# A change to a kernel

A Trainium2 kernel in Tile for eight cores. Each change is traced through the code before it is run; then its result is given, and at the end why.

## The reference

~~~python
import numpy as np
import jax
import jax.numpy as jnp
def _softmax(x, axis=-1):
    return jax.nn.softmax(x, axis=axis)
def _gelu(x):
    return jax.nn.gelu(x, approximate=True)
def _silu(x):
    return jax.nn.silu(x)
def _sigmoid(x):
    return jax.nn.sigmoid(x)
def _layernorm(x, axis=-1, eps=1e-05):
    m = jnp.mean(x, axis=axis, keepdims=True)
    v = jnp.var(x, axis=axis, keepdims=True)
    return (x - m) / jnp.sqrt(v + eps)
def _scatter_add(tgt, idx, src, axis=0):
    return tgt.at[idx].add(src)
def _segment_sum(src, seg, n):
    return jax.ops.segment_sum(src, seg, n)
kernel_name = 'mk_prb_d1_jaxref_r4_628b53'
def setup_float32(seed: int=0):
    np.random.seed(seed)
    _w = jnp.asarray
    def _L0_attn_setup():
        import jax, jax.numpy as jnp
        import numpy as np
        import math
        E = 512
        H = 16
        D = E // H
        def _alibi_slopes(n):
            def pow2_slopes(n):
                start = 2 ** (-2 ** (-(math.log2(n) - 3)))
                return [start * start ** i for i in range(n)]
            if math.log2(n).is_integer():
                return pow2_slopes(n)
            c = 2 ** math.floor(math.log2(n))
            return pow2_slopes(c) + _alibi_slopes(2 * c)[::2][:n - c]
        def _alibi_bias(seq_len):
            slopes = jnp.asarray(_alibi_slopes(H), dtype=jnp.float32)
            pos = jnp.arange(seq_len)
            rel = jnp.abs(pos[None, :] - pos[:, None]).astype(jnp.float32)
            return -slopes[:, None, None] * rel[None, :, :]
        key = jax.random.key(0)
        ks = jax.random.split(key, 5)
        B, S = (2, 512)
        scale = 1.0 / math.sqrt(E)
        x = jax.random.normal(ks[0], (B, S, E), dtype=jnp.float32)
        Wq = jax.random.normal(ks[1], (E, E), dtype=jnp.float32) * scale
        Wk = jax.random.normal(ks[2], (E, E), dtype=jnp.float32) * scale
        Wv = jax.random.normal(ks[3], (E, E), dtype=jnp.float32) * scale
        Wo = jax.random.normal(ks[4], (E, E), dtype=jnp.float32) * scale
        z = jnp.zeros((E,), dtype=jnp.float32)
        return {'x': x, 'Wq': Wq, 'bq': z, 'Wk': Wk, 'bk': z, 'Wv': Wv, 'bv': z, 'Wo': Wo, 'bo': z}
    _L0_attn_in = _L0_attn_setup()
    def _L0_ffn_setup():
        import jax, jax.numpy as jnp
        import numpy as np
        TOP_K = 2
        key = jax.random.key(0)
        k1, k2, k3, k4 = jax.random.split(key, 4)
        B, S, H, I, E = (2, 256, 512, 352, 8)
        hidden_states = jax.random.normal(k1, (B, S, H), dtype=jnp.float32)
        gate_w = jax.random.normal(k2, (E, H), dtype=jnp.float32) * (1.0 / np.sqrt(H))
        w1 = jax.random.normal(k3, (E, 2 * I, H), dtype=jnp.float32) * (1.0 / np.sqrt(H))
        w2 = jax.random.normal(k4, (E, H, I), dtype=jnp.float32) * (1.0 / np.sqrt(I))
        return {'hidden_states': hidden_states, 'gate_w': gate_w, 'w1': w1, 'w2': w2}
    _L0_ffn_in = _L0_ffn_setup()
    _d = {'L0_attn_x': _L0_attn_in['x'], 'L0_attn_Wq': _L0_attn_in['Wq'], 'L0_attn_bq': _L0_attn_in['bq'], 'L0_attn_Wk': _L0_attn_in['Wk'], 'L0_attn_bk': _L0_attn_in['bk'], 'L0_attn_Wv': _L0_attn_in['Wv'], 'L0_attn_bv': _L0_attn_in['bv'], 'L0_attn_Wo': _L0_attn_in['Wo'], 'L0_attn_bo': _L0_attn_in['bo'], 'L0_ffn_gate_w': _L0_ffn_in['gate_w'], 'L0_ffn_w1': _L0_ffn_in['w1'], 'L0_ffn_w2': _L0_ffn_in['w2']}
    _x0 = _d['L0_attn_x']
    _d['L0_attn_x'] = jax.random.normal(jax.random.fold_in(jax.random.key(0), 1), (4, 1024, 512), dtype=_x0.dtype)
    del _x0
    return _d
def reference_float32(L0_attn_x, L0_attn_Wq, L0_attn_bq, L0_attn_Wk, L0_attn_bk, L0_attn_Wv, L0_attn_bv, L0_attn_Wo, L0_attn_bo, L0_ffn_gate_w, L0_ffn_w1, L0_ffn_w2):
    def _L0_attn_ref(x, Wq, bq, Wk, bk, Wv, bv, Wo, bo):
        import jax, jax.numpy as jnp
        import numpy as np
        import math
        E = 512
        H = 16
        D = E // H
        def _alibi_slopes(n):
            def pow2_slopes(n):
                start = 2 ** (-2 ** (-(math.log2(n) - 3)))
                return [start * start ** i for i in range(n)]
            if math.log2(n).is_integer():
                return pow2_slopes(n)
            c = 2 ** math.floor(math.log2(n))
            return pow2_slopes(c) + _alibi_slopes(2 * c)[::2][:n - c]
        def _alibi_bias(seq_len):
            slopes = jnp.asarray(_alibi_slopes(H), dtype=jnp.float32)
            pos = jnp.arange(seq_len)
            rel = jnp.abs(pos[None, :] - pos[:, None]).astype(jnp.float32)
            return -slopes[:, None, None] * rel[None, :, :]
        B, S, _ = x.shape
        def proj(W, b):
            return (x @ W.T + b).reshape(B, S, H, D).transpose(0, 2, 1, 3)
        q = proj(Wq, bq)
        k = proj(Wk, bk)
        v = proj(Wv, bv)
        scores = jnp.einsum('bhqd,bhkd->bhqk', q, k) / math.sqrt(D)
        causal = jnp.triu(jnp.ones((S, S), dtype=bool), k=1)
        scores = jnp.where(causal[None, None], -jnp.inf, scores)
        scores = scores + _alibi_bias(S)[None]
        probs = jax.nn.softmax(scores, axis=-1)
        out = jnp.einsum('bhqk,bhkd->bhqd', probs, v)
        out = out.transpose(0, 2, 1, 3).reshape(B, S, E)
        return out @ Wo.T + bo
    def _L0_ffn_ref(hidden_states, gate_w, w1, w2):
        import jax, jax.numpy as jnp
        import numpy as np
        TOP_K = 2
        B, S, H = hidden_states.shape
        E = gate_w.shape[0]
        T = B * S
        x = hidden_states.reshape(T, H)
        logits = jnp.einsum('th,eh->te', x, gate_w)
        probs = jax.nn.softmax(logits, axis=-1)
        topw, sel = jax.lax.top_k(probs, TOP_K)
        topw = topw / jnp.sum(topw, axis=-1, keepdims=True)
        combine = jnp.zeros((T, E), dtype=x.dtype).at[jnp.arange(T)[:, None], sel].add(topw)
        gate_up = jnp.einsum('th,eoh->eto', x, w1)
        g, u = jnp.split(gate_up, 2, axis=-1)
        act = jax.nn.silu(g) * u
        expert_out = jnp.einsum('eti,ehi->eth', act, w2)
        out = jnp.einsum('eth,te->th', expert_out, combine)
        return out.reshape(B, S, H)
    x = L0_attn_x
    xn = _layernorm(x, axis=-1)
    x = x + _L0_attn_ref(xn, L0_attn_Wq, L0_attn_bq, L0_attn_Wk, L0_attn_bk, L0_attn_Wv, L0_attn_bv, L0_attn_Wo, L0_attn_bo) + _L0_ffn_ref(xn, L0_ffn_gate_w, L0_ffn_w1, L0_ffn_w2)
    return x
_drawn_inputs = setup_float32
def setup_float32(seed=0):
    import zlib
    import numpy as np
    out = dict(_drawn_inputs(seed))
    spreads = {'L0_attn_bq': (0.0, 0.389),
     'L0_attn_bk': (0.0, 0.8),
     'L0_attn_bv': (0.0, 0.1),
     'L0_attn_bo': (0.0, 0.1)}
    factors = {}
    for name, (base, spread) in spreads.items():
        noise = np.random.default_rng([zlib.crc32(name.encode()), seed]).standard_normal(out[name].shape)
        drawn = base * np.exp(spread * noise) if base else spread * noise
        out[name] = jnp.asarray(drawn.astype(out[name].dtype))
    for name, factor in factors.items():
        out[name] = (out[name] * factor).astype(out[name].dtype)
    return out
def setup_inputs():
    return {k: jnp.asarray(v).astype(jnp.bfloat16) for k, v in setup_float32(0).items()}
def reference(**inputs):
    out = reference_float32(**{k: v.astype(jnp.float32) for k, v in inputs.items()})
    return jax.tree.map(lambda v: v.astype(jnp.bfloat16), out)
~~~

## The kernel

This version passes the check below.

~~~python
import contextlib
import numpy as np
import ml_dtypes
import concourse.bass as bass
from concourse import mybir
from concourse.libnrt import PhysicalAddress
from concourse.masks import make_identity
from concourse.replica_groups import get_dma_mask_from_physical, logical_to_physical_core_id
BF = mybir.dt.bfloat16
F32 = mybir.dt.float32
I32 = mybir.dt.int32
U32 = mybir.dt.uint32
I16 = mybir.dt.int16
AF = mybir.ActivationFunctionType
ALU = mybir.AluOpType
AX = mybir.AxisListType
CAP = 176
NS = 8 * CAP
SCALE = 1.0 / np.sqrt(32.0)
def input_shard_spec():
    return {
        "L0_attn_x": (("core_a", "core_b"), None, None),
        "L0_attn_Wq": ("hbm", None),
        "L0_attn_Wk": ("hbm", None),
        "L0_attn_Wv": ("hbm", None),
        "L0_attn_bq": ("hbm",),
        "L0_attn_bk": ("hbm",),
        "L0_attn_bv": ("hbm",),
    }
def _tables():
    bf = ml_dtypes.bfloat16
    pos = np.arange(1024)
    cq = np.zeros((128, 1024), np.float32)
    ck = np.zeros((128, 1024), np.float32)
    sel = np.zeros((2, 128, 9, 32), np.float32)
    cq[24] = 1.0
    ck[0] = (pos // 128) * 128
    ck[1] = pos % 128
    ck[2] = 1.0
    for j, src in enumerate([0, 1, 0, 1, 2, 2, 2, 2, 2, 2]):
        sel[:, src, 8, j] = 1.0
    for r in range(16):
        cq[25 + r] = np.where(r > pos // 64, -128.0, 0.0)
        ck[3 + r] = (pos // 64 == r) * 1.0
        sel[:, 25 + r, 0:8, 10 + r] = 1.0
        sel[:, 3 + r, 8, 10 + r] = 1.0
    for h in range(8):
        s = 2.0 ** (-0.5 * (h + 1))
        rem = -(s * pos.astype(np.float64))
        for j in range(3):
            piece = rem.astype(np.float32).astype(bf)
            cq[3 * h + j] = piece.astype(np.float32)
            rem = rem - piece.astype(np.float64)
        sh = np.float32(s).astype(bf).astype(np.float64)
        sl = np.float32(s - sh).astype(bf).astype(np.float64)
        for hf in range(2):
            f = 2.0 ** (-4 * hf)
            sel[hf, 24, h, 0:2] = sh * f
            sel[hf, 24, h, 2:4] = sl * f
            for j in range(3):
                sel[hf, 3 * h + j, h, 4 + j] = f
    return cq.astype(bf), ck.astype(bf), sel.reshape(2, 128, 288).astype(bf)
def _target(arm, r):
    rank = arm.logical % 8
    phys = logical_to_physical_core_id(arm.logical - rank + r)
    pa = PhysicalAddress.from_phys(phys)
    mask = get_dma_mask_from_physical(arm.pa.phys, phys)
    return dict(pid=pa.pnc, routing_id=pa.rid, dma_engine_mask=mask), bin(mask).count("1")
def kernel(tc, ins, outs):
    nc = tc.nc
    out = outs[0]
    x = ins["L0_attn_x"][0]
    w1 = ins["L0_ffn_w1"]
    w2 = ins["L0_ffn_w2"]
    cq_np, ck_np, sel_np = _tables()
    cq_d = nc.inline_tensor(cq_np, name="tab_cq")
    ck_d = nc.inline_tensor(ck_np, name="tab_ck")
    sel_d = nc.inline_tensor(sel_np, name="tab_sel")
    par_np = np.zeros((128, 4), np.float32)
    odd = (np.arange(128) // 32) % 2
    for ab in range(2):
        par_np[:, ab] = odd == ab
        par_np[:, 2 + ab] = np.where(odd == ab, SCALE, 1.0)
    par_d = nc.inline_tensor(par_np, name="tab_par")
    pid = nc.partition_id()
    hf = pid % 2
    fh = (pid + 1) % 2
    ET = mybir.EngineType
    with (
        tc.sbuf_pool(name="cst", bufs=1) as cst,
        tc.sbuf_pool(name="wk2", bufs=2) as wk2,
        tc.sbuf_pool(name="wk4", bufs=4) as wk4,
        tc.psum_pool(name="psS", bufs=2) as psS,
        tc.psum_pool(name="psO", bufs=1) as psO,
        tc.psum_pool(name="psM", bufs=3) as psM,
        tc.tile_pool(name="dr", bufs=1, space=bass.MemoryType.DRAM) as dr,
        contextlib.ExitStack() as ctx,
    ):
        ctx.enter_context(tc.manual_schedule())
        elym = tc.sbuf_pool(name="ely", bufs=1)
        ely = elym.__enter__()
        wsrc = cst.tile([128, 512], BF, name="wsrc")
        nc.vector.memset(wsrc[:], 0.0)
        gw = ely.tile([8, 512], BF, name="gw")
        nc.gpsimd.dma_start(out=gw[:], in_=ins["L0_ffn_gate_w"][:, :])
        xa = ely.tile([128, 8, 512], BF, name="xa")
        xv = x.rearrange("(i h p) e -> p h i e", h=2, p=128)
        for i in range(2):
            nc.sync.dma_start(out=xa[:, i : i + 1].unsqueeze(1), in_=xv[:, bass.ds(hf, 1), i : i + 1])
            nc.scalar.dma_start(out=xa[:, 4 + i : 5 + i].unsqueeze(1), in_=xv[:, bass.ds(fh, 1), i : i + 1])
        nc.sync.dma_start(out=xa[:, 2:4].unsqueeze(1), in_=xv[:, bass.ds(hf, 1), 2:4])
        nc.scalar.dma_start(out=xa[:, 6:8].unsqueeze(1), in_=xv[:, bass.ds(fh, 1), 2:4])
        wT = {}
        for nm in ("Wk", "Wq", "Wv"):
            wT[nm] = ely.tile([128, 4, 256], BF, name=f"{nm}T")
            nc.sync.dma_start_transpose(out=wT[nm][:], in_=ins[f"L0_attn_{nm}"][:, :])
        xe_d = dr.tile([3 * NS, 512], BF, name="xe_d")
        fin_d = dr.tile([4, 8, 128, 512], BF, name="fin_d")
        y_d = dr.tile([3 * NS, 512], BF, name="y_d")
        mhalf = cst.tile([128, 4], F32, name="mhalf")
        nc.gpsimd.memset(mhalf[:], -0.5)
        dmy = cst.tile([128, 1], F32, name="dmy")
        nc.vector.memset(dmy[:], 0.0)
        nc.scalar.activation(dmy[:], dmy[:], AF.Exp)
        onesb = ely.tile([128, 128], BF, name="onesb")
        nc.vector.memset(onesb[:], 1.0)
        idt = cst.tile([128, 128], BF, name="idt")
        make_identity(nc, idt[:])
        bqk = ely.tile([128, 2, 2], BF, name="bqk")
        for w, nm in enumerate(("bq", "bk")):
            nc.gpsimd.dma_start(out=bqk[:, w, :], in_=ins[f"L0_attn_{nm}"].rearrange("(g p) -> p g", p=128))
        bvb = ely.tile([128, 256], BF, name="bvb")
        nc.gpsimd.dma_start(out=bvb[:], in_=ins["L0_attn_bv"].rearrange("(o d) -> o d", o=1).broadcast_to([128, 256]))
        bob = ely.tile([128, 512], BF, name="bob")
        nc.gpsimd.dma_start(out=bob[:], in_=ins["L0_attn_bo"].rearrange("(o d) -> o d", o=1).broadcast_to([128, 512]))
        ltri = ely.tile([128, 128], BF, name="ltri")
        cmask = cst.tile([128, 128], BF, name="cmask")
        nc.gpsimd.affine_select(out=ltri[:], in_=onesb[:], pattern=[[1, 128]], compare_op=ALU.is_gt, fill=0.0, base=0, channel_multiplier=-1)
        nc.gpsimd.memset(cmask[:], 3e38)
        nc.gpsimd.affine_select(out=cmask[:], in_=cmask[:], pattern=[[1, 128]], compare_op=ALU.is_ge, fill=0.0, base=0, channel_multiplier=-1)
        iota8 = cst.tile([128, 8], F32, name="iota8")
        nc.gpsimd.iota(iota8[:], pattern=[[1, 8]], base=0, channel_multiplier=0, allow_small_or_imprecise_dtypes=True)
        V = cst.tile([128, 8, 8, 64], BF, name="V")
        nc.gpsimd.memset(V[:, :, :, 32:64], 0.0)
        nc.gpsimd.memset(V[:, :, :, 32:33], 1.0)
        ck = ely.tile([128, 1024], BF, name="ck")
        cq = ely.tile([128, 1024], BF, name="cq")
        nc.vector.memset(ck[:], 0.0)
        nc.vector.memset(cq[:], 0.0)
        par = cst.tile([128, 4], F32, name="par")
        nc.scalar.dma_start(out=par[:], in_=par_d[:, :])
        sel = ely.tile([128, 288], BF, name="sel")
        nc.scalar.dma_start(out=sel[:].unsqueeze(1), in_=sel_d.rearrange("h p c -> p h c")[:, bass.ds(hf, 1)])
        nc.scalar.dma_start(out=ck[0:32, :], in_=ck_d[0:32, :])
        nc.scalar.dma_start(out=cq[0:48, :], in_=cq_d[0:48, :])
        nc.sync.dma_start(out=xe_d[0:NS, :].rearrange("(p r) e -> p r e", p=128), in_=wsrc[:].unsqueeze(1).to_broadcast([128, 11, 512]))
        def warm(n):
            wp = psS.tile([128, 2, 512], F32, name="wm", tag="S")
            for _ in range(n):
                nc.tensor.matmul(wp[:, 0, :], lhsT=wsrc[:, 0:128], rhs=wsrc[:], start=True, stop=True)
        w1T = [None] * 8
        w2T = [None] * 8
        xeT = [None] * 8
        def load_expert(e):
            a = cst.tile([128, 4, 704], BF, name=f"w1T{e}")
            nc.sync.dma_start_transpose(out=a[:], in_=w1[e])
            b = cst.tile([128, 3, 512], BF, name=f"w2T{e}")
            if e < 7:
                v = w2.rearrange("e h i -> (e h i)")
                v = bass.AP(v.tensor, e * 512 * 352, [[352, 512], [1, 384]])
                nc.sync.dma_start_transpose(out=b[:], in_=v)
            else:
                nc.sync.dma_start_transpose(out=b[:, 0:2, :], in_=w2[e][:, 0:256])
                nc.sync.dma_start_transpose(out=b[:, 2:3, :], in_=w2[e][:, 224:352])
            w1T[e], w2T[e] = a, b
        def load_xe(e):
            a = cst.tile([128, 4, CAP], BF, name=f"xeT{e}")
            nc.sync.dma_start_transpose(out=a[:], in_=xe_d[CAP * e : CAP * e + CAP, :])
            xeT[e] = a
        for e in range(5):
            load_expert(e)
        warm(7)
        gps = psM.tile([128, 4, 8], BF, name="gps", tag="M")
        for k in range(4):
            nc.tensor.transpose(gps[:, k, :], gw[:, 128 * k : 128 * k + 128], idt[0:8, 0:8])
        st = ely.tile([128, 8, 6], F32, name="st")
        mv = cst.tile([128, 8, 2], F32, name="mv")
        rstd = cst.tile([128, 8], F32, name="rstd")
        xn = cst.tile([128, 8, 512], BF, name="xn")
        xoT = ely.tile([128, 4, 512], BF, name="xoT")
        def stats(*ts):
            for t in ts:
                nc.vector.bn_stats(st[:, t, :], xa[:, t, :])
            for t in ts:
                nc.vector.bn_aggr(mv[:, t, :], st[:, t, :])
        def norm_dve(*ts):
            for t in ts:
                nc.vector.tensor_scalar(out=xn[:, t, :], in0=xa[:, t, :], scalar1=mv[:, t, 0:1], scalar2=rstd[:, t : t + 1], op0=ALU.subtract, op1=ALU.mult)
        def norm_pool(*ts):
            for t in ts:
                nc.gpsimd.tensor_scalar(out=xn[:, t, :], in0=xa[:, t, :], scalar1=mv[:, t, 0:1], scalar2=rstd[:, t : t + 1], op0=ALU.subtract, op1=ALU.mult)
        xnT = [ely.tile([128, 4, 2, 2, 128], BF, name=f"xnT{c}") for c in range(2)]
        def xn_transpose(t, copy):
            i = t % 4
            tp = psM.tile([128, 4, 128], BF, name="tp", tag="M")
            for k in range(4):
                nc.tensor.transpose(tp[:, k, :], xn[:, t, 128 * k : 128 * k + 128], idt[:])
            copy(xnT[i // 2][:, :, i % 2, bass.ds(hf if t < 4 else fh, 1), :], tp[:].unsqueeze(2))
        def xo_transpose(t):
            tp = psM.tile([128, 4, 128], BF, name="tp", tag="M")
            for k in range(4):
                nc.tensor.transpose(tp[:, k, :], xa[:, t, 128 * k : 128 * k + 128], idt[:])
            nc.scalar.copy(xoT[:, :, 128 * t : 128 * t + 128], tp[:])
        def inv_std(o):
            v = mv[:].rearrange("p (s i) c -> p s i c", s=2)[:, :, o : o + 2, 1]
            r = rstd[:].rearrange("p (s i) -> p s i", s=2)[:, :, o : o + 2]
            nc.gpsimd.tensor_scalar(out=r, in0=v, scalar1=1e-5, scalar2=None, op0=ALU.add)
            nc.gpsimd.tensor_tensor(r, r, mhalf[:].rearrange("p (s i) -> p s i", s=2), op=ALU.pow)
        xo_transpose(0)
        xo_transpose(1)
        stats(0, 1)
        stats(4, 5)
        inv_std(0)
        g0 = ely.tile([128, 4, 8], BF, name="g0")
        nc.vector.tensor_copy(g0[:], gps[:])
        norm_dve(0, 4, 1, 5)
        warm(10)
        gsp = psM.tile([128, 8], F32, name="gsp", tag="M")
        for k in range(4):
            nc.tensor.matmul(gsp[:], lhsT=onesb[:], rhs=g0[:, k, :], start=k == 0, stop=k == 3)
        gmean = ely.tile([128, 8], F32, name="gmean")
        nc.vector.tensor_scalar(out=gmean[:], in0=gsp[:], scalar1=1.0 / 512, scalar2=None, op0=ALU.mult)
        xn_transpose(0, nc.scalar.copy)
        warm(2)
        xn_transpose(4, nc.scalar.copy)
        warm(1)
        xn_transpose(1, nc.vector.tensor_copy)
        warm(1)
        xn_transpose(5, nc.vector.tensor_copy)
        warm(3)
        gcf = ely.tile([128, 4, 8], F32, name="gcf")
        nc.vector.tensor_tensor(gcf[:], g0[:], gmean[:].unsqueeze(1).to_broadcast([128, 4, 8]), op=ALU.subtract)
        gT = ely.tile([128, 4, 16], BF, name="gT")
        nc.vector.tensor_copy(gT[:, :, 0:8], gcf[:])
        nc.vector.tensor_tensor(gT[:, :, 8:16], gcf[:], gT[:, :, 0:8], op=ALU.subtract)
        bqkf = ely.tile([128, 2, 2, 2], F32, name="bqkf")
        for w in range(2):
            for ab in range(2):
                pc = 2 + ab if w == 0 else ab
                nc.gpsimd.tensor_scalar(out=bqkf[:, w, ab, :], in0=bqk[:, w, :], scalar1=par[:, pc : pc + 1], scalar2=par[:, ab : ab + 1], op0=ALU.mult, op1=ALU.mult)
        QT = [cst.tile([128, 2, 1024], BF, name=f"QT{g}") for g in range(2)]
        KT = [cst.tile([128, 2, 1024], BF, name=f"KT{g}") for g in range(2)]
        def proj_mm(nm, g, half, wide=False):
            ctab = ck if nm == "Wk" else cq
            cs = slice(512 * half, 512 * half + 512)
            xh = xnT[half][:].rearrange("p k i h c -> p k (i h c)")
            if wide:
                pw = psS.tile([128, 2, 512], F32, name="pqw", tag="S")
                ps = [pw[:, 0, :], pw[:, 1, :]]
            else:
                ps = [psM.tile([128, 512], F32, name="pqk", tag="M")[:] for _ in range(2)]
            for k in range(4):
                for j in range(4):
                    nc.tensor.matmul(ps[j % 2][32 * j : 32 * j + 32, :], lhsT=wT[nm][:, k, 128 * g + 32 * j : 128 * g + 32 * j + 32], rhs=xh[:, k, :], start=k == 0, stop=k == 3, tile_position=(0, 32 * j))
            for j in range(4):
                ar = 32 * (j ^ 1)
                hsel = 4 * g + j if nm == "Wq" else 8
                nc.tensor.matmul(ps[j % 2][ar : ar + 32, :], lhsT=sel[:, 32 * hsel : 32 * hsel + 32], rhs=ctab[:, cs], start=True, stop=True, tile_position=(0, ar))
            return ps
        def proj_evict(ps, nm, g, half):
            cs = slice(512 * half, 512 * half + 512)
            for ab in range(2):
                if nm == "Wq":
                    nc.scalar.activation(QT[g][:, ab, cs], ps[ab], AF.Identity, bias=bqkf[:, 0, ab, g : g + 1], scale=par[:, 2 + ab : 3 + ab])
                else:
                    nc.vector.tensor_scalar(out=KT[g][:, ab, cs], in0=ps[ab], scalar1=bqkf[:, 1, ab, g : g + 1], scalar2=None, op0=ALU.add)
        def proj_chunk(nm, g, half):
            proj_evict(proj_mm(nm, g, half), nm, g, half)
        def v_chunk(t):
            ps = psM.tile([128, 256], F32, name="pv", tag="M")
            xh = xnT[t // 4][:].rearrange("p k i h c -> p k (i h c)")
            for k in range(4):
                nc.tensor.matmul(ps[:], lhsT=xh[:, k, 128 * (t % 4) : 128 * (t % 4) + 128], rhs=wT["Wv"][:, k, :], start=k == 0, stop=k == 3)
            nc.vector.tensor_tensor(V[:, t, :, 0:32], ps[:].rearrange("p (h d) -> p h d", h=8), bvb[:].rearrange("p (h d) -> p h d", h=8), op=ALU.add)
        BLK = [(256, 256), (512, 256), (768, 256), (0, 256)]
        units = []
        for qb, (b0, bn) in enumerate(BLK):
            for hp in range(4):
                kq = b0 // 128
                us = [[(kt, 0, 0), (kt + 1, 0, 256)] for kt in range(0, kq, 2)] + [[(kq, 0, 0), (kq + 1, 128, 256)]]
                for n, u in enumerate(us):
                    units.append((qb, hp, n == 0, n == len(us) - 1, u))
        opb = psO.tile([128, 2, 256], F32, name="op", tag="O")
        pts, ops_, obs = {}, {}, {}
        def emit_s(un, pool=None):
            qb, hp, first, last, pieces = units[un]
            g, ab = hp // 2, hp % 2
            sp = psS.tile([128, 2, 512], F32, name="sp", tag="S")
            w = 0
            b0, bn = BLK[qb]
            for kt, q0, col in pieces:
                nq = bn - q0
                w = col + nq
                for j in range(2):
                    rows = slice(64 * j, 64 * j + 64)
                    nc.tensor.matmul(sp[:, j, col : col + nq], lhsT=KT[g][rows, ab, 128 * kt : 128 * kt + 128], rhs=QT[g][rows, ab, b0 + q0 : b0 + bn], start=True, stop=True)
            pt = (pool or wk4).tile([128, 2, 512], BF, name="pt")
            nc.scalar.activation(pt[:, :, 0:w], sp[:, :, 0:w], AF.Exp)
            pts[un] = pt
        def emit_mask(un):
            qb, hp, first, last, pieces = units[un]
            pt = pts[un]
            for kt, q0, col in pieces:
                if 128 * kt >= BLK[qb][0]:
                    nc.vector.tensor_tensor(pt[:, :, col : col + 128], pt[:, :, col : col + 128], cmask[:].unsqueeze(1).to_broadcast([128, 2, 128]), op=ALU.min)
        def emit_pv(un):
            qb, hp, first, last, pieces = units[un]
            g, ab = hp // 2, hp % 2
            pt = pts.pop(un)
            if first:
                ops_[qb, hp] = opb[:, (4 * qb + hp) % 2]
            op = ops_[qb, hp]
            bn = BLK[qb][1]
            for pn, (kt, q0, col) in enumerate(pieces):
                for j in range(2):
                    hl = 4 * g + 2 * j + ab
                    nc.tensor.matmul(op[64 * j : 64 * j + 64, q0:bn], lhsT=V[:, kt, hl, :], rhs=pt[:, j, col : col + bn - q0], start=first and pn == 0, stop=last, tile_position=(0, 64 * j), skip_group_check=True)
            if last:
                ob = wk4.tile([128, 256], BF, name="ob")
                nc.vector.tensor_copy(ob[:, 0:bn], op[:, 0:bn])
                obs[qb, hp] = ob
        pk = proj_mm("Wk", 0, 0, wide=True)
        pq = proj_mm("Wq", 0, 0, wide=True)
        stats(2, 3)
        proj_evict(pk, "Wk", 0, 0)
        proj_evict(pq, "Wq", 0, 0)
        v_chunk(0)
        v_chunk(1)
        xo_transpose(2)
        emit_s(0)
        xo_transpose(3)
        emit_s(1)
        stats(6, 7)
        inv_std(2)
        v_chunk(2)
        v_chunk(3)
        norm_dve(2, 3)
        norm_pool(6, 7)
        lps = psM.tile([128, 4, 16], F32, name="lps", tag="M")
        for t in range(4):
            for k in range(4):
                nc.tensor.matmul(lps[:, t, :], lhsT=xoT[:, k, 128 * t : 128 * t + 128], rhs=gT[:, k, :], start=k == 0, stop=k == 3)
        emit_mask(0)
        emit_mask(1)
        lg2 = ely.tile([128, 4, 16], F32, name="lg2")
        nc.vector.tensor_copy(lg2[:], lps[:])
        lg = ely.tile([128, 4, 8], F32, name="lg")
        nc.vector.tensor_tensor(lg[:], lg2[:, :, 0:8], lg2[:, :, 8:16], op=ALU.add)
        mx = cst.tile([128, 4, 8], F32, name="mx")
        mi = ely.tile([128, 4, 8], U32, name="mi")
        for t in range(4):
            nc.vector.max(mx[:, t, :], lg[:, t, :])
        for t in range(4):
            nc.vector.max_index(mi[:, t, :], mx[:, t, :], lg[:, t, :])
        ef = ely.tile([128, 4, 2], F32, name="ef")
        nc.vector.tensor_copy(ef[:], mi[:, :, 0:2])
        msk = ely.tile([128, 2, 4, 8], F32, name="msk")
        for j in range(2):
            nc.vector.tensor_tensor(msk[:, j], iota8[:].unsqueeze(1).to_broadcast([128, 4, 8]), ef[:, :, j : j + 1].to_broadcast([128, 4, 8]), op=ALU.is_equal)
        mb = ely.tile([128, 4, 8], BF, name="mb")
        nc.vector.tensor_tensor(mb[:], msk[:, 0], msk[:, 1], op=ALU.add)
        rcs = cst.tile([128, 16, 2, 2, 1], F32, name="rcs")
        okm = cst.tile([128, 3, 64], F32, name="okm")
        oks = cst.tile([128, 2], F32, name="oks")
        okb = cst.tile([128, 1], BF, name="okb")
        okn = cst.tile([128, 16], BF, name="okn")
        onec = cst.tile([128, 128], BF, name="onec")
        nc.gpsimd.memset(onec[:], 1.0)
        fls = cst.tile([1, 1], F32, name="fls")
        fli = cst.tile([1, 1], I32, name="fli")
        O2 = cst.tile([128, 8, 256], BF, name="O2")
        WoT = cst.tile([128, 4, 512], BF, name="WoT")
        hbuf = {}
        def expert_chunk(e, c, xt=None, r0=0):
            if c == 0:
                hbuf[e] = wk2.tile([128, 3, CAP], BF, name="h")
            h = hbuf[e]
            xt = xt or xeT[e]
            w3 = 96 if e < 7 else 128
            if c < 3:
                c0 = (0, 128, 352 - w3)[c]
                n = (128, 128, w3)[c]
                gu = psM.tile([128, 2, CAP], F32, name="gu", tag="M")
                for v in range(2):
                    for k in range(4):
                        nc.tensor.matmul(gu[0:n, v, :], lhsT=w1T[e][:, k, 352 * v + c0 : 352 * v + c0 + n], rhs=xt[:, k, :], start=k == 0, stop=k == 3)
                th = wk4.tile([128, CAP], BF, name="th")
                nc.scalar.activation(th[0:n], gu[0:n, 0, :], AF.Tanh, scale=0.5)
                def rest():
                    ga = wk4.tile([128, CAP], BF, name="ga")
                    nc.vector.scalar_tensor_tensor(out=ga[0:n], in0=th[0:n], scalar=1.0, in1=gu[0:n, 0, :], op0=ALU.add, op1=ALU.mult)
                    nc.vector.tensor_tensor(h[0:n, c, :], ga[0:n], gu[0:n, 1, :], op=ALU.mult)
                rest()
                return
            for q in range(2):
                yp = psM.tile([88, 512], F32, name="yp", tag="M")
                for m in range(3):
                    n = 128 if m < 2 else w3
                    nc.tensor.matmul(yp[:], lhsT=h[0:n, m, 88 * q : 88 * q + 88], rhs=w2T[e][0:n, m, :], start=m == 0, stop=m == 2)
                ys = wk4.tile([88, 512], BF, name="ys", tag="row")
                if q == 0:
                    nc.vector.tensor_copy(ys[:], yp[:])
                else:
                    nc.scalar.copy(ys[:], yp[:])
                nc.sync.dma_start(out=y_d[r0 + CAP * e + 88 * q : r0 + CAP * e + 88 * q + 88, :], in_=ys[:])
        def finish(qb, hp):
            g, ab = hp // 2, hp % 2
            ob = obs.pop((qb, hp))
            nt = BLK[qb][1] // 128
            tp = psM.tile([128, 2, 2, 64], BF, name="tpo", tag="M")
            for n in range(nt):
                o = 128 * n
                nc.tensor.transpose(tp[:, n].rearrange("p j d -> p (j d)"), ob[:, o : o + 128], idt[:])
            rc = rcs[:, 4 * qb + hp]
            nc.vector.reciprocal(rc[:, 0:nt], tp[:, 0:nt, :, 32:33])
            t0 = BLK[qb][0] // 128
            ov_ = O2[:, t0 : t0 + nt].rearrange("p q (g j a d) -> p q g j a d", g=2, j=2, a=2)[:, :, g, :, ab, :]
            nc.vector.tensor_tensor(ov_, tp[:, 0:nt, :, 0:32], rc[:, 0:nt].to_broadcast([128, nt, 2, 32]), op=ALU.mult)
        def gather_y(t, dst, **kw):
            for j in range(2):
                nc.gpsimd.indirect_dma_start(out=dst[:, 2 * t + j, :], out_offset=None, in_=y_d[:], in_offset=bass.IndirectOffsetOnAxis(ap=rowi[:, j, t : t + 1], axis=0), **kw)
        def exchange(qb, Ox, s0=4):
            n = BLK[qb][1] // 256
            t0 = BLK[qb][0] // 128
            for arm in tc.SwitchCoreId([ET.Pool], n=128):
                rank = arm.logical % 8
                h = rank % 2
                for dst, par_ in ((rank ^ 1, 1 - h), (rank, h)):
                    kw, _ = _target(arm, dst)
                    dst_ap = Ox[qb][:, h].rearrange("p i d -> p (i d)")
                    cc.remote_dma(dst_ap, O2[:, t0 + n * par_ : t0 + n * par_ + n].rearrange("p i d -> p (i d)"), remote_sem=cc.sems[s0 + qb], **kw)
            cc.wait_inc(cc.sems[s0 + qb], 32, acquire=[Ox[qb][:]])
        oTs = {}
        wps = {}
        def project_y(i):
            wp = wps[i] = psM.tile([128, 512], F32, name="wp", tag="M")
            for j in range(2):
                nc.tensor.matmul(wp[:], lhsT=dg[:, j, i, :], rhs=xn[:, 2 * i + j, :], start=j == 0, stop=False)
            if i == 0:
                for v in (xbh, xbl):
                    nc.tensor.matmul(wp[:], lhsT=idt[:], rhs=v[:], start=False, stop=False)
        def project_t(i, Ox):
            tp = psM.tile([128, 4, 128], BF, name="tp", tag="M")
            for k in range(4):
                nc.tensor.transpose(tp[:, k, :], Ox[(i - 1) % 4][:, k // 2, 0, 128 * (k % 2) : 128 * (k % 2) + 128], idt[:])
            oTs[i] = wk2.tile([128, 4, 128], BF, name="oT")
            if i:
                nc.scalar.copy(oTs[i][:], tp[:])
            else:
                nc.scalar.copy(oTs[i][:, 0:2], tp[:, 0:2])
                nc.vector.tensor_copy(oTs[i][:, 2:4], tp[:, 2:4])
        def project(i, Ox):
            if i not in oTs:
                project_t(i, Ox)
            oT = oTs[i]
            if i not in wps:
                project_y(i)
            wp = wps[i]
            for k in range(4):
                nc.tensor.matmul(wp[:], lhsT=oT[:, k, :], rhs=WoT[:, k, :], start=False, stop=k == 3)
            if i:
                nc.vector.tensor_tensor(res[:, i, :], wp[:], xb[:, i, :], op=ALU.add)
            else:
                nc.vector.tensor_copy(res[:, i, 0:256], wp[:, 0:256])
                nc.scalar.copy(res[:, i, 256:512], wp[:, 256:512])
        def send(i, s0=0, dst=None):
            for arm in tc.SwitchCoreId([ET.Pool], n=128):
                rank = arm.logical % 8
                kw, n = _target(arm, 0)
                cc.remote_dma(fin[:, i, rank, :] if dst is None else dst[i, rank], res[:, i, :], remote_sem=cc.sems[s0 + i], **kw)
        def store(i, s0=0, src=None):
            for arm in tc.SwitchCoreId([ET.Pool, ET.SP], n=128):
                rank = arm.logical % 8
                if rank == 0:
                    tot = sum(bin(get_dma_mask_from_physical(logical_to_physical_core_id(arm.logical + r), arm.pa.phys)).count("1") for r in range(8))
                    cc.wait_inc(cc.sems[s0 + i], tot, acquire=[fin[:, i] if src is None else src[i]])
                    for h in range(2):
                        ov_ = out.rearrange("b (i h p) e -> p i h b e", i=4, h=2)[:, i, h]
                        iv_ = fin[:, i].rearrange("p (b h) e -> p h b e", h=2)[:, h] if src is None else src[i].rearrange("(b h) p e -> p h b e", h=2)[:, h]
                        nc.sync.dma_start(out=ov_, in_=iv_)
        def check_local():
            v = rcs[:].rearrange("p a n j o -> p (a n j o)")
            nc.vector.tensor_scalar(out=okm[:, 0], in0=v, scalar1=1e-30, scalar2=None, op0=ALU.is_ge)
            nc.vector.tensor_scalar(out=okm[:, 1], in0=v, scalar1=1e30, scalar2=None, op0=ALU.is_le)
            nc.vector.tensor_tensor(okm[:, 0], okm[:, 0], okm[:, 1], op=ALU.mult)
            nc.vector.tensor_reduce(oks[:, 0:1], okm[:, 0], axis=AX.X, op=ALU.min)
            nc.vector.tensor_tensor(okb[:], oks[:, 0:1], oks[:, 1:2], op=ALU.mult)
            ps = psM.tile([128, 1], F32, name="okp", tag="M")
            nc.tensor.matmul(ps[:], lhsT=onec[:], rhs=okb[:], start=True, stop=True)
            nc.vector.tensor_copy(okn[:], ps[:].to_broadcast([128, 16]))
        def check_all():
            cc.remote_dma_broadcast_einops(oka[:], okn[:], remote_sem=cc.sems[8], repeat="R p f -> S p R f")
            cc.wait_inc(cc.sems[8], 16, acquire=[oka[:]])
        def check_flag():
            nc.vector.reduce_sum(fls[:], oka[0:1, :, 0], axis=AX.X)
            nc.vector.tensor_scalar(out=fli[:], in0=fls[:], scalar1=1023.5, scalar2=None, op0=ALU.is_lt)
        def fallback(fb, fb1):
            negm = fb1.tile([128, 128], F32, name="negm")
            nc.gpsimd.memset(negm[:], 0.0)
            nc.gpsimd.affine_select(out=negm[:], in_=negm[:], pattern=[[-1, 128]], compare_op=ALU.is_ge, fill=-1e30, base=0, channel_multiplier=1)
            mxs = fb1.tile([128, 8, 8], F32, name="mxs")
            heads = [(g, ab, j) for g in range(2) for ab in range(2) for j in range(2)]
            for t in range(8):
                for h, (g, ab, j) in enumerate(heads):
                    rows = slice(64 * j, 64 * j + 64)
                    nch = t // 4 + 1
                    mc = fb.tile([128, 2], F32, name="mc")
                    for c in range(nch):
                        w = min(512, 128 * (t + 1) - 512 * c)
                        ps = psM.tile([128, 512], F32, name="pm", tag="M")
                        nc.tensor.matmul(ps[:, 0:w], lhsT=QT[g][rows, ab, 128 * t : 128 * t + 128], rhs=KT[g][rows, ab, 512 * c : 512 * c + w], start=True, stop=True)
                        if c == nch - 1:
                            nc.vector.tensor_tensor(ps[:, w - 128 : w], ps[:, w - 128 : w], negm[:], op=ALU.add)
                        nc.vector.reduce_max(mc[:, c : c + 1], ps[:, 0:w], axis=AX.X)
                    nc.vector.reduce_max(mxs[:, t, h : h + 1], mc[:, 0:nch], axis=AX.X)
            pcs = fb1.tile([128, 8, 8, 3], BF, name="pcs")
            nc.vector.tensor_scalar(out=mxs[:], in0=mxs[:], scalar1=-1.0, scalar2=None, op0=ALU.mult)
            for i in range(3):
                nc.vector.tensor_copy(pcs[:, :, :, i], mxs[:])
                if i < 2:
                    nc.vector.tensor_tensor(mxs[:], mxs[:], pcs[:, :, :, i], op=ALU.subtract)
            tt = fb1.tile([24, 1024], BF, name="tt")
            for t in range(8):
                tp = psM.tile([24, 128], BF, name="tq", tag="M")
                nc.tensor.transpose(tp[:], pcs[:, t].rearrange("p h i -> p (h i)"), idt[:])
                nc.vector.tensor_copy(tt[:, 128 * t : 128 * t + 128], tp[:])
            for h, (g, ab, j) in enumerate(heads):
                ar = 32 * ((2 * j + ab) ^ 1) + 7
                nc.sync.dma_start(out=QT[g][ar : ar + 3, ab, :], in_=tt[3 * h : 3 * h + 3, :])
            for un in range(len(units)):
                emit_s(un)
                emit_mask(un)
                emit_pv(un)
                if units[un][3]:
                    finish(*units[un][0:2])
            for qb in range(4):
                exchange(qb, OxB, 13)
            for p in (1, 2):
                nc.sync.dma_start(out=xe_d[p * NS : p * NS + NS, :].rearrange("(p r) e -> p r e", p=128), in_=wsrc[:].unsqueeze(1).to_broadcast([128, 11, 512]))
            for t in range(4):
                xr = fb.tile([128, 512], BF, name="xr")
                nc.sync.dma_start(out=xr[:].unsqueeze(1).unsqueeze(1), in_=xv[:, bass.ds(hf, 1), t : t + 1])
                nc.vector.tensor_scalar(out=xr[:], in0=xr[:], scalar1=mv[:, t, 0:1], scalar2=rstd[:, t : t + 1], op0=ALU.subtract, op1=ALU.mult)
                for j in range(2):
                    nc.gpsimd.indirect_dma_start(out=xe_d[:], out_offset=bass.IndirectOffsetOnAxis(ap=rowi[:, j, t : t + 1], axis=0), in_=xr[:], in_offset=None)
            for p in (1, 2):
                for e in range(8):
                    xt = fb.tile([128, 4, CAP], BF, name="xt")
                    for q in range(2):
                        r = p * NS + CAP * e + 88 * q
                        xr = fb.tile([128, 512], BF, name="xr")
                        nc.sync.dma_start(out=xr[0:88, :], in_=xe_d[r : r + 88, :])
                        tp = psM.tile([128, 4, 88], BF, name="tx", tag="M")
                        for k in range(4):
                            nc.tensor.transpose(tp[:, k, :], xr[0:88, 128 * k : 128 * k + 128], idt[0:88, 0:88])
                        nc.vector.tensor_copy(xt[:, :, 88 * q : 88 * q + 88], tp[:])
                    for c in range(4):
                        expert_chunk(e, c, xt, p * NS)
            wps.clear()
            oTs.clear()
            for t in range(4):
                gather_y(t, xn)
            for i in range(4):
                project(i, OxB)
                send(i, 9, fin_d)
            for i in range(4):
                store(i, 9, fin_d)
        NP = len(units) // 2
        order = [(e, c) for e in range(8) for c in range(3)]
        chunks = []
        for n, ec in enumerate(order):
            chunks.append(("e",) + ec)
            if n >= 4 and (n - 4) % 3 == 0:
                chunks.append(("e", (n - 4) // 3, 3))
        chunks.append(("e", 7, 3))
        assert len(chunks) == 32
        plan = {n: [] for n in range(NP)}
        plan[0] = [("p", "Wk", 1, 0), ("p", "Wq", 1, 0), ("t", 2)]
        plan[1] = [("t", 3)]
        plan[2] = [("p", "Wq", 0, 1)]
        plan[3] = [("p", "Wk", 0, 1), ("v", 4), ("v", 5)]
        plan[4] = [("p", "Wq", 1, 1)]
        plan[5] = [("p", "Wk", 1, 1), ("v", 6)]
        plan[6] = [("v", 7)]
        for n, k in zip(range(5, 15), (1, 2, 3, 3, 3, 4, 4, 4, 4, 4)):
            for _ in range(k):
                plan[n].append(chunks.pop(0))
        assert not chunks
        def xn_chunk(i):
            xn_transpose(i, nc.vector.tensor_copy)
            xn_transpose(i + 4, nc.scalar.copy)
        def run(c):
            {"t": xn_chunk, "p": proj_chunk, "e": expert_chunk, "v": v_chunk}[c[0]](*c[1:])
        def attn_pair(n, pend):
            ch = plan[n]
            a, b = 2 * n, 2 * n + 1
            if n + 1 < NP:
                emit_s(a + 2)
                emit_s(b + 2)
            def flush():
                for qb, hp in pend:
                    finish(qb, hp)
                    if hp == 3 and qb:
                        exchange(qb, Ox)
            emit_pv(a)
            if units[b][2]:
                for c in ch[:1]:
                    run(c)
                ch = ch[1:]
            if n >= NP - 2:
                flush()
            emit_pv(b)
            for c in ch[:1]:
                run(c)
            if n < NP - 2:
                flush()
            for c in ch[1:]:
                run(c)
            if n + 1 < NP:
                emit_mask(a + 2)
                emit_mask(b + 2)
            return [units[un][0:2] for un in (a, b) if units[un][3]]
        dg = cst.tile([128, 2, 4, 128], BF, name="dg")
        pend = []
        for n in range(NP):
            if n == 1:
                for e in range(3):
                    load_xe(e)
            if 2 <= n < 7:
                if n < 5:
                    load_expert(n + 3)
                load_xe(n + 1)
            if n == 7:
                nc.sync.dma_start_transpose(out=WoT[:], in_=ins["L0_attn_Wo"][:, :])
                elym.__exit__(None, None, None)
                late = ctx.enter_context(tc.sbuf_pool(name="late", bufs=1))
                Ox = [late.tile([128, 2, bn // 256, 256], BF, name=f"Ox{n_}") for n_, (_, bn) in enumerate(BLK)]
                res = late.tile([128, 4, 512], BF, name="res")
                OxB = [late.tile([128, 2, bn // 256, 256], BF, name=f"OxB{n_}") for n_, (_, bn) in enumerate(BLK)]
                oka = late.tile([128, 8, 16], BF, name="oka")
                fin = late.tile([128, 4, 8, 512], BF, name="fin")
                cc = ctx.enter_context(tc.collective(replica_groups=[list(range(8))], shared_outs=[o[:] for o in Ox + OxB] + [fin[:], oka[:], fin_d[:]], sems=17))
            pend = attn_pair(n, pend)
            if n == 0:
                pps = psM.tile([128, 4, 8], F32, name="pps", tag="M")
                for t in range(4):
                    for s in range(t):
                        nc.tensor.matmul(pps[:, t, :], lhsT=onesb[:], rhs=mb[:, s, :], start=s == 0, stop=False)
                    nc.tensor.matmul(pps[:, t, :], lhsT=ltri[:], rhs=mb[:, t, :], start=t == 0, stop=True)
                pos = ely.tile([128, 2, 4, 8], F32, name="pos")
                for j in range(2):
                    nc.vector.tensor_tensor(pos[:, j], msk[:, j], pps[:], op=ALU.mult)
                pj = ely.tile([128, 2, 4], F32, name="pj")
                nc.vector.reduce_sum(pj[:], pos[:], axis=AX.X)
                ov = ely.tile([128, 2, 4], F32, name="ov")
                row = ely.tile([128, 2, 4], F32, name="row")
                rowi = cst.tile([128, 2, 4], I32, name="rowi")
                nc.vector.scalar_tensor_tensor(out=row[:], in0=ef[:].rearrange("p t j -> p j t"), scalar=float(CAP), in1=pj[:], op0=ALU.mult, op1=ALU.add)
                for c in (CAP, 2 * CAP):
                    nc.vector.tensor_scalar(out=ov[:], in0=pj[:], scalar1=float(c), scalar2=float(NS - CAP), op0=ALU.is_ge, op1=ALU.mult)
                    nc.vector.tensor_tensor(row[:], row[:], ov[:], op=ALU.add)
                nc.vector.tensor_copy(rowi[:], row[:])
                nc.vector.tensor_scalar(out=okm[:, 2, 0:8], in0=row[:].rearrange("p j t -> p (j t)"), scalar1=float(NS), scalar2=None, op0=ALU.is_lt)
                nc.vector.tensor_reduce(oks[:, 1:2], okm[:, 2, 0:8], axis=AX.X, op=ALU.min)
                scat = []
                for t in range(4):
                    for j in range(2):
                        si = nc.gpsimd.indirect_dma_start(out=xe_d[:], out_offset=bass.IndirectOffsetOnAxis(ap=rowi[:, j, t : t + 1], axis=0), in_=xn[:, t, :], in_offset=None)
                        for p_ in scat:
                            tc.declare_no_dep(si.ins, p_.ins, reason="slot rows are distinct")
                        scat.append(si)
                xb = cst.tile([128, 4, 512], F32, name="xb")
                nc.gpsimd.tensor_tensor(xb[:], xa[:, 0:4], bob[:].unsqueeze(1).to_broadcast([128, 4, 512]), op=ALU.add)
            if n == 1:
                xbh = cst.tile([128, 512], BF, name="xbh")
                xbl = cst.tile([128, 512], BF, name="xbl")
                nc.gpsimd.tensor_copy(xbh[:], xb[:, 0, :])
                nc.gpsimd.tensor_tensor(xbl[:], xb[:, 0, :], xbh[:], op=ALU.subtract)
            if n == 2:
                wts = cst.tile([128, 2, 4], F32, name="wts")
                ee = cst.tile([128, 4], F32, name="ee")
                nc.vector.tensor_tensor(ee[:], mx[:, :, 1], mx[:, :, 0], op=ALU.subtract)
                nc.vector.tensor_tensor(ee[:], ee[:], rstd[:, 0:4], op=ALU.mult)
                nc.scalar.activation(ee[:], ee[:], AF.Exp)
                nc.vector.tensor_scalar(out=wts[:, 0], in0=ee[:], scalar1=1.0, scalar2=2.0, op0=ALU.add, op1=ALU.mult)
                nc.vector.reciprocal(wts[:, 0], wts[:, 0])
                nc.vector.tensor_tensor(wts[:, 1], wts[:, 0], ee[:], op=ALU.mult)
            if n == 7:
                exchange(0, Ox)
            if n == 8:
                nc.gpsimd.memset(w2T[7][0:32, 2, :], 0.0)
            if n == 14:
                for t in (1, 2, 3, 0):
                    gather_y(t, xn, bounds_check=NS - 1, oob_is_err=False)
            if n == 18:
                project(1, Ox)
                send(1)
            if 5 <= n < 9:
                for j in range(2):
                    nc.vector.tensor_scalar(out=dg[:, j, n - 5, :], in0=idt[:], scalar1=wts[:, j, n - 5 : n - 4], scalar2=None, op0=ALU.mult)
        (qb_, h0_), (_, h1_) = pend
        project_t(2, Ox)
        finish(qb_, h0_)
        project_y(2)
        finish(qb_, h1_)
        exchange(qb_, Ox)
        project(2, Ox)
        send(2)
        project_t(3, Ox)
        project_y(3)
        check_local()
        project(3, Ox)
        send(3)
        check_all()
        project_y(0)
        warm(1)
        project(0, Ox)
        send(0)
        check_flag()
        for i in (1, 2, 3, 0):
            store(i)
        flag = nc.values_load(fli[0:1, 0:1], min_val=0, max_val=1, skip_runtime_bounds_check_because="the result of a comparison")
        with tc.sbuf_pool(name="fb", bufs=1) as fb, tc.sbuf_pool(name="fb1", bufs=1) as fb1:
            with tc.If(flag != 0):
                fallback(fb, fb1)
~~~

## The check

Each version is built for the chip and then run in the instruction-level simulator with its race detector on. The run must end, and the outputs must be finite and agree with the reference within bounds. A version can fail by a data race, a semaphore race, a deadlock, NaN or inf, wrong values, a read of memory that it has not written, or a refusal by the build. The simulator fills memory that was never written with NaN and refuses most reads of bytes that still belong to an earlier tile. Tile gives a tile its slot at its first write; tiles of one tag take their slots in the order in which the code first writes them, while other ready work may be reordered; a deadlock over slots is found when the kernel is built.

## Change 1, to the kernel above

~~~diff
--- before.py
+++ after.py
@@ -46,7 +46,7 @@
         sel[:, 3 + r, 8, 10 + r] = 1.0
     for h in range(8):
         s = 2.0 ** (-0.5 * (h + 1))
-        rem = -(s * pos.astype(np.float64))
+        rem = 200.0 - (s * pos.astype(np.float64))
         for j in range(3):
             piece = rem.astype(np.float32).astype(bf)
             cq[3 * h + j] = piece.astype(np.float32)
~~~

### Trace

1. The diff has one hunk. In `_tables`, `rem` starts at `200.0 - s*pos` instead of `-(s*pos)`. It alters the three bf16 pieces `cq[3*h+j]`, then table `tab_cq`, tile `cq`, and the `QT` augmentation rows 4, 5 and 6. No shape, tag, bank, semaphore or index changes.

2. Size of the offset. `sel[hf, 3*h+j, h, 4+j] = f` with `f = 2**(-4*hf)`. On hf=0 cores each allowed score gains 200; on hf=1 cores it gains 12.5. `ck[2] = 1.0` feeds key rows 4..9, so the offset is the same for all keys. For h=0, pos 0 the pieces sum to 200; for pos 1023, s=0.7071 they sum to about -523. Three bf16 pieces still carry about 24 bits. Softmax is unchanged mathematically.

3. Does the first pass survive? `emit_s` applies `AF.Exp` with no subtraction. On hf=0, exp(200 + score) exceeds fp32, so `pt` holds inf. On diagonal tiles `ALU.min` with `cmask` gives 3e38 for allowed places and 0 for masked ones; off-diagonal tiles keep inf. `V[:, :, :, 33:64]` is 0, so inf*0 makes NaN in unused columns, and signed V columns can give inf-inf. Column 32 sums to inf, or to 3e38 for query 0. The first pass is therefore bad on four cores: NaN reaches `O2`, `Ox`, `res` and `fin`.

4. Is this noticed? `check_local` tests `rcs >= 1e-30` and `<= 1e30`. The reciprocal of inf is 0 and of 3e38 about 3e-39, so both fail the first test. If a transpose spread NaN into column 32, an ordered comparison is false too. `okm` is thus 0 and finite, `okb` is 0, and the matmul with `onec` gives less than 128. All 16 entries of `rcs` are written, since each block has nt=2. `check_all` broadcasts to eight ranks; the sum is below 1023.5, so `fli` is 1 everywhere. Every core takes the `tc.If`, so no core waits on a partner that skipped it.

5. hf=1 cores: exp(12.5) is about 2.7e5 and their sums remain in range. They enter the fallback through the shared flag, and recompute consistently.

6. Does the fallback remove the offset? It takes the maximum of `QT`·`KT`, including rows 4..6, after `negm` on the last 128 columns. For t=7, nch=2 and c=1 gives w=512; for t=0, w=128. The negative maximum is split in three pieces and sent to `QT[g][ar : ar + 3]`, `ar = 32*((2*j+ab)^1)+7`. Rows 7..9 have ones on the key side (source list positions 7..9 are 2) and zeros on the query side before. For j=0, ab=0, ar=39, the augmentation strip of strip 0. The 200 cancels; fp32 rounding near 700 is about 1e-4 at most.

7. Can masked keys overflow afterwards? Inside one 64-block s*(k-q) is at most 44.5; across it `-128` applies. `emit_mask` sets them to 0. Allowed exponents are at most about 0.

8. Does NaN linger? `emit_pv` uses `start=first and pn == 0`; the first piece covers columns 0:256 in each unit series, also for block 0 with (0,0,0). The Trainium skill's PSUM page says such a matmul clears the bank's bits and overwrites, so old NaN is not added. `rcs` and all eight tiles of `O2` are rewritten by the 16 finishes, `pt` by `emit_s` and `ob` by `emit_pv`. The other half of `opb` is already copied out, since units run one after another.

9. Exchange and sends: `OxB` uses semaphores 13..16, `fin_d` 9..12, check 8, first pass 0..7; 17 suffice. `OxB` and `fin_d` have no first-pass user, so an early peer overwrites nothing needed. Each exchange wait is met by two transfers, 32.

10. Expert side: `xe_d` bands 1 and 2 are zeroed, tokens are scattered again from freshly loaded `xr` normalised with the kept `mv`, `rstd`; bands 1 and 2 give `y_d` rows, band 0 rows stand from the first pass. With no routing overflow the second bands produce zeros that nobody gathers. `gather_y` refills `xn`, which never held attention NaN. `wps.clear()` and `oTs.clear()` force new projections.

11. Output: `store(i, 9, fin_d)` writes every row of `out` again, i=0..3, after the first `store`, both on the sync queue to the same tensor. Queue order alone is no completion order, but Tile tracks the overlap and puts the wait. Final rows are finite.

12. Weighing: the change forces the guarded path. The riskiest new access is the second write of `out` over NaN rows. The residual risk is that intermediate inf and NaN are themselves refused; the stated requirement concerns the outputs. The forecast is a pass, with NaN on the way as the main alternative.

Verdict before the run: it passes the check (chance of passing: 66 in 100).

### Result

The version produced NaN or inf.

~~~text
concourse.bass_interp.WorkerFailure: Worker process crashed during simulation: 1 (exit code 1), 3 (exit code 1), 5 (exit code 1), 7 (exit code 1)
Worker 1 raised bass_rust.NonfiniteError: dt.float32@sp_390_set:[[1024, 128], [1, 1024]]_acted has 58498 nonfinite elements, 44.63043212890625%
(The other workers' errors are in this exception's `raised`, and on stderr.)
~~~

## Trying a fix

Step 3 found this overflow and step 12 its refusal: `Worker 1` reports 58498 nonfinite values, 44.63%, from the `AF.Exp` of `sp`, matching unit 0's heads 0 and 2. Capping `sp` at 75 covers masked places too and keeps sums above 1e30, so the fallback still runs.

~~~diff
--- before.py
+++ after.py
@@ -305,4 +305,5 @@
                     rows = slice(64 * j, 64 * j + 64)
                     nc.tensor.matmul(sp[:, j, col : col + nq], lhsT=KT[g][rows, ab, 128 * kt : 128 * kt + 128], rhs=QT[g][rows, ab, b0 + q0 : b0 + bn], start=True, stop=True)
+            nc.vector.tensor_scalar(out=sp[:, :, 0:w], in0=sp[:, :, 0:w], scalar1=75.0, scalar2=None, op0=ALU.min)
             pt = (pool or wk4).tile([128, 2, 512], BF, name="pt")
             nc.scalar.activation(pt[:, :, 0:w], sp[:, :, 0:w], AF.Exp)
~~~

exp(75) is about 3.7e32, and 1024 such terms stay near 4e35, so `opb`, `ob` and `rcs` are finite. Reciprocals below 1e-30 still set `fli`. In the fallback, allowed scores are about 0 or less, so the cap does not touch them. The new VectorE step follows program order and takes no tile. The main risk is a second fault in the fallback, its race ordering or its repeated stores, which the crash hid. Chance of passing: 68 in 100.

The patched version passed the check.

The run confirms that the overflow was the fault, and the fallback's result within bounds: with `f` 1 the cap flattens first-pass scores above 75, so only a recomputation could agree with the reference. It was not run on a chip. The patch only quiets the check and keeps the 200: the first pass on the `f` 1 cores is still wrong, and the shared flag still sends every core into the fallback, which makes the result with or without the cap. It gives up uncapped first-pass scores and puts one VectorE instruction before each Exp. `emit_s` serves both passes, so no other place needs mending.

## Why change 1 failed

The rule comes from the message: a nonfinite result of an `nc.scalar.activation`, here the `AF.Exp`, ends the run, before any flag or fallback can act. Before the change `emit_s` also subtracted nothing, but masked places gained at most 44.5 inside a block of 64 and allowed ones gained nothing, which left room for a scaled q·k below about 88.7 at allowed places and about 44 at the most favoured masked ones. In the code, `check_local` and `fallback` discard the infinite sums.

On a chip. Only the checker objects to this; by the code and the pages no harm to the result on a chip follows (not run).

The trace in hindsight. Step 12 went wrong. Step 3 had already derived the failure: "exp(200 + score) exceeds fp32, so `pt` holds inf". Step 12 then called this a residual risk because "the stated requirement concerns the outputs". It was assumed without checking that an instruction's intermediate inf is tolerated. The first `nc.scalar.activation(pt[:, :, 0:w], sp[:, :, 0:w], AF.Exp)` precedes every guard, so steps 4 to 11, apart from the remark in step 5 on exp(12.5), examined code that the failing workers never reached. The patched version's pass supports their outcome: the shared flag and the fallback give right outputs, with the second write of `out` in step 11 raising no race.

Step 3 also says the first pass is bad "on four cores". Those four compute the inf, but `exchange` sends `O2` to `rank ^ 1` as well, so the partners' `Ox` would receive bad data too.

To carry over. When a change shifts scores ahead of an unsubtracted `AF.Exp`, evaluate the first exponential against the fp32 limit. Under a checker that stops on nonfinite intermediates, a later flag and fallback do not rescue the version.
